# A change to a kernel

A Trainium2 kernel in Tile. Each change is traced through the code before it is run; then its result is given, and at the end why.

## The inputs

From the reference program:

~~~python
kernel_name = 'mk_decoder_preln_d4_seqx_r8_5da453'
~~~

The reference program's inputs, by name, type and shape:

~~~text
x: float32 [32, 128, 128]
ctx_1024: float32 [32, 128, 128]
mask_BxS2_ik0: int32 [32, 128]
mask_BxSxS2_fk0: float32 [32, 128, 128]
L0_attn_in_proj_w: float32 [800, 128]
L0_attn_conv_w: float32 [512, 4]
L0_attn_conv_b: float32 [512]
L0_attn_dt_bias: float32 [32]
L0_attn_A_log: float32 [32]
L0_attn_D_skip: float32 [32]
L0_attn_norm_w: float32 [256]
L0_attn_out_proj_w: float32 [128, 256]
L0_attn_ln_w: float32 [128]
L0_attn_ln_b: float32 [128]
L0_xattn_Wq1: float32 [128, 512]
L0_xattn_Wk1: float32 [128, 512]
L0_xattn_Wv1: float32 [128, 512]
L0_xattn_Wk2: float32 [128, 512]
L0_xattn_Wv2: float32 [128, 512]
L0_xattn_Wo: float32 [512, 128]
L0_xattn_bo: float32 [128]
L0_ffn_gate_w: float32 [16, 128]
L0_ffn_gate_bias: float32 [16]
L0_ffn_Wg: float32 [16, 64, 128]
L0_ffn_Wu: float32 [16, 64, 128]
L0_ffn_Wd: float32 [16, 128, 64]
L0_ffn_Ws_g: float32 [128, 128]
L0_ffn_Ws_u: float32 [128, 128]
L0_ffn_Ws_d: float32 [128, 128]
L1_attn_Wc_down: float32 [128, 64]
L1_attn_Wq_up: float32 [64, 128]
L1_attn_Wkv_up: float32 [64, 16]
L1_attn_Wc_proj: float32 [128, 128]
L1_xattn_Wq: float32 [128, 128]
L1_xattn_bq: float32 [128]
L1_xattn_Wk: float32 [128, 128]
L1_xattn_bk: float32 [128]
L1_xattn_Wv: float32 [128, 128]
L1_xattn_bv: float32 [128]
L1_xattn_Wo: float32 [128, 128]
L1_xattn_bo: float32 [128]
L1_ffn_rw1: float32 [128, 128]
L1_ffn_rb1: float32 [128]
L1_ffn_rw2: float32 [128, 8]
L1_ffn_rb2: float32 [8]
L1_ffn_ew1: float32 [8, 128, 256]
L1_ffn_eb1: float32 [8, 256]
L1_ffn_ew2: float32 [8, 256, 128]
L1_ffn_eb2: float32 [8, 128]
L2_attn_wq: float32 [128, 128]
L2_attn_bq: float32 [128]
L2_attn_wk: float32 [128, 128]
L2_attn_bk: float32 [128]
L2_attn_wv: float32 [128, 128]
L2_attn_bv: float32 [128]
L2_xattn_wq: float32 [128, 128]
L2_xattn_wk: float32 [128, 128]
L2_xattn_wv: float32 [128, 128]
L2_xattn_fc_w: float32 [128, 128]
L2_xattn_fc_b: float32 [128]
L2_xattn_rel_table: float32 [511, 16]
L2_ffn_Wr: float32 [128, 8]
L2_ffn_Wu: float32 [7, 128, 512]
L2_ffn_Wg: float32 [7, 128, 512]
L2_ffn_Wd: float32 [7, 512, 128]
L2_ffn_Wu_s: float32 [128, 512]
L2_ffn_Wg_s: float32 [128, 512]
L2_ffn_Wd_s: float32 [512, 128]
L3_attn_key_param: float32 [1, 32, 128]
L3_attn_Wq: float32 [128, 128]
L3_attn_bq: float32 [128]
L3_attn_Wk: float32 [128, 128]
L3_attn_bk: float32 [128]
L3_attn_Wv: float32 [128, 128]
L3_attn_bv: float32 [128]
L3_attn_Wo: float32 [128, 128]
L3_attn_bo: float32 [128]
L3_xattn_Wout: float32 [128, 128]
L3_xattn_bout: float32 [128]
L3_ffn_weight_q: int8 [128, 128]
L3_ffn_weight_scale: float32 [128]
L3_ffn_bias: float32 [128]
~~~

## The kernel

This version passes the check below. Parts that the changes do not touch are left out, as marked.

~~~python
from contextlib import ExitStack
import numpy as np
import concourse.bacc as bacc
import concourse.bass as bass
import concourse.tile as tile
from concourse import mybir
from concourse.bass_utils import run_bass_kernel_spmd
F32 = mybir.dt.float32
BF16 = mybir.dt.bfloat16
I32 = mybir.dt.int32
I8 = mybir.dt.int8
AF = mybir.ActivationFunctionType
# ... lines 13 to 15 left out
B, S, D = 32, 128, 128
VALS = 6
CBLS = 4
HALF = B * S // 2
G = 8
J = 4
UNIT = 1536
EPS = 1e-5
# ... lines 24 to 26 left out
        self.at, self.parts, self.n = {}, [], 0
# ... lines 28 to 30 left out
        self.at[name] = (a.shape[0], self.n, a.shape[1])
        self.parts.append(a)
        self.n += a.shape[1]
    def array(self, rows=128):
# ... lines 35 to 38 left out
    def view(self, t, name, rows=None):
        r, c, n = self.at[name]
        return t[0 : rows or r, c : c + n]
def constants():
# ... lines 43 to 62 left out
    c.add("nhalf", np.full((128, 4), -0.5))
# ... lines 64 to 72 left out
def layout(i):
    first, small, rows, wide = Columns(), Columns(), Columns(), Columns()
    w = i["L0_attn_in_proj_w"].T
    first.add("zd", np.concatenate([w[:, :256], w[:, 768:]], 1))
    first.add("xbc", w[:, 256:768])
    first.add("out", split(i["L0_attn_out_proj_w"].T))
# ... lines 79 to 81 left out
    first.add("D", split(np.repeat(i["L0_attn_D_skip"], 8)[:, None]))
# ... lines 83 to 95 left out
    for name in ("L2_attn_bv", "L3_attn_bv"):
        rows.add(name, i[name][None])
# ... lines 98 to 104 left out
    for name in ("Wq", "Wk", "Wv", "Wo"):
        w = i["L1_xattn_" + name].T
        small.add("x1_" + name, w)
        small.add("a3_" + name, i["L3_attn_" + name])
    for name in ("wq", "wk", "wv"):
        small.add("a2_" + name, i["L2_attn_" + name].T)
        w = i["L2_xattn_" + name].T
        small.add("x2_" + name, w)
    small.add("x2_fc", i["L2_xattn_fc_w"].T)
    small.add("f2_Wr", i["L2_ffn_Wr"])
    small.add("a3_kp", i["L3_attn_key_param"][0].T)
    small.add("x3_W", i["L3_xattn_Wout"].T)
# ... lines 117 to 123 left out
    small.add("f0_gate", i["L0_ffn_gate_w"].T)
    small.add("f0_sg", i["L0_ffn_Ws_g"].T)
    small.add("f0_su", i["L0_ffn_Ws_u"].T)
    small.add("f0_sd", i["L0_ffn_Ws_d"].T)
# ... lines 128 to 136 left out
    up = i["L1_ffn_ew1"].transpose(1, 0, 2).reshape(128, 2048)
    down = split(i["L1_ffn_ew2"].reshape(2048, 128))
    unit(up[:, :1024])
    unit(up[:, 1024:], down[:, :512])
    unit(down[:, 512:])
    shared = (i["L2_ffn_Wu_s"], i["L2_ffn_Wg_s"], split(i["L2_ffn_Wd_s"]))
    unit(*shared)
    experts = [(i["L2_ffn_Wu"][e], i["L2_ffn_Wg"][e], split(i["L2_ffn_Wd"][e])) for e in range(7)] + [shared]
    experts = np.concatenate([np.concatenate(parts, 1) for parts in experts], 0)
    return first, small, wide, rows, np.concatenate(units, 1), experts
class Ordered:
# ... lines 148 to 151 left out
    def __getattr__(self, name):
        f = getattr(self.engine, name)
        def call(*args, **kwargs):
            d = f(*args, **kwargs)
            if self.kept:
                if self.last is not None:
                    info = mybir.DependencyInfo(mybir.DependencyClass.NoSync, mybir.DependencyReason.DATA)
                    self.tc.add_manual_dep(d.ins, self.last.name, info, reason="the order of the program")
                self.last = d.ins
            return d
        return call
def program(ctx, tc, cols, x, ctxt, mask, drop, dfirst, dsmall, dwide, drows, dunits, dexperts, dconst, drel, dwq, out):
    nc = tc.nc
    V, A, T = (Ordered(tc, engine) for engine in (nc.vector, nc.scalar, nc.tensor))
    P, SY = nc.gpsimd, nc.sync
    cfirst, csmall, cwide, crows, cconst = cols
    const = ctx.enter_context(tc.tile_pool(name="const", bufs=1))
    units = ctx.enter_context(tc.tile_pool(name="units", bufs=4))
    big = ctx.enter_context(tc.tile_pool(name="big", bufs=1))
    mid = ctx.enter_context(tc.tile_pool(name="mid", bufs=1))
    sm = ctx.enter_context(tc.tile_pool(name="sm", bufs=4))
    dram = ctx.enter_context(tc.tile_pool(name="dram", bufs=1, space=bass.MemoryType.DRAM))
    pp = ctx.enter_context(tc.tile_pool(name="pp", bufs=2, space=PSUM))
    def ps(shape=(128, 512), dtype=F32):
        return pp.tile(list(shape), dtype, tag="ps", name="ps", bufs=2)
    def two(shape=(128, 2, 512)):
        return pp.tile(list(shape), F32, tag="two", name="two", bufs=2)
# ... lines 179 to 184 left out
    def gmid(shape=(128, 512), dtype=F32):
        return mid.tile(list(shape), dtype, tag="gmid", name="gmid", bufs=10)
    def bmid(shape=(128, 512)):
        return mid.tile(list(shape), F32, tag="bmid", name="bmid", bufs=5)
    def small(*shape):
        n = int(np.prod(shape))
        return sm.tile([128, *shape], F32, tag=f"s{n}", name="s", bufs=4 if n < 128 else 2)
    def follow(*engines):
        for e in (V, A, T):
            e.keep(e in engines)
    def mm(o, lhsT, rhs, start=True, stop=True):
        T.matmul(o, lhsT=lhsT, rhs=rhs, start=start, stop=stop)
    def turn_over(o, t):
        T.transpose(o, t, ident)
# ... lines 199 to 206 left out
    def evac(o, p):
        turn[0] ^= 1
        if turn[0]:
            A.copy(o, p)
# ... lines 211 to 213 left out
    K = {n: cconst.view(cs, n) for n in cconst.at}
    ident = K["ident"]
    xg = []
    for i in range(G):
        t = const.tile([128, J, D], F32, name=f"x{i}")
        SY.dma_start(out=t, in_=x[i * J : i * J + J].rearrange("b s d -> s b d"))
        xg.append(t)
# ... lines 221 to 229 left out
    A.dma_start(out=ws, in_=dsmall)
# ... lines 231 to 234 left out
    U = {}
    def load_units(*which):
        for u in which:
            t = units.tile([128, UNIT], F32, tag="unit", name=f"u{u}")
            SY.dma_start(out=t, in_=dunits[:, u * UNIT : (u + 1) * UNIT])
            U[u] = t
    ones1 = K["ones"][0:1, :]
    ones4 = K["ones4"]
# ... lines 243 to 245 left out
    V.tensor_copy(identb, ident)
    causal, acausal = (const.tile([128, n], BF16, name=name) for n, name in ((128, "causal"), (64, "acausal")))
    V.tensor_copy(causal, K["causal"])
# ... lines 249 to 254 left out
    def load_ctx(i):
        t = gmid((128, J, D))
# ... lines 257 to 264 left out
    def norm(src, o, by=None, by2=None):
        st, mv, rs = small(J, 6), small(J, 2), small(J)
        for j in range(J):
            V.bn_stats(st[:, j, :], src[:, j, :])
        for j in range(J):
            V.bn_aggr(mv[:, j, :], st[:, j, :])
        if by is not None:
            P.tensor_tensor(rs, mv[:, :, 1], by2, ALU.mult)
            P.tensor_scalar(rs, rs, EPS, None, ALU.add)
        else:
            P.tensor_scalar(rs, mv[:, :, 1], EPS, None, ALU.add)
        P.tensor_tensor(rs, rs, K["nhalf"], ALU.pow)
        if by is not None:
            P.tensor_tensor(rs, rs, by, ALU.mult)
        for j in range(J):
            V.tensor_scalar(o[:, j, :], src[:, j, :], mv[:, j, 0:1], rs[:, j : j + 1], ALU.subtract, ALU.mult)
    def norm_act(src, o):
        st, mv, rs, sh = small(J, 6), small(J, 2), small(J), small(J)
        for j in range(J):
            V.bn_stats(st[:, j, :], src[:, j, :])
        for j in range(J):
            V.bn_aggr(mv[:, j, :], st[:, j, :])
        V.tensor_scalar(rs, mv[:, :, 1], EPS, None, ALU.add)
        P.tensor_tensor(rs, rs, K["nhalf"], ALU.pow)
        yield
        V.scalar_tensor_tensor(sh, mv[:, :, 0], -1.0, rs, ALU.mult, ALU.mult)
        for j in range(J):
            A.activation(o[:, j, :], src[:, j, :], AF.Identity, bias=sh[:, j : j + 1], scale=rs[:, j : j + 1])
        yield
    def layernorm_act(i):
        xn = mid.tile([128, J, D], F32, tag="xn", name="xn", bufs=2)
        steps = norm_act(xg[i], xn)
        next(steps)
        yield
        next(steps)
        xnT = mid.tile([128, 512], F32, tag="xnT", name="xnT", bufs=2)
        transposed(xn, xnT, A.copy)
        yield xnT
    def layernorm(i, xn=None, xnT=None):
        if xn is None:
            xn = mid.tile([128, J, D], F32, tag="xn", name="xn", bufs=2)
            xnT = mid.tile([128, 512], F32, tag="xnT", name="xnT", bufs=2)
        norm(xg[i], xn)
        transposed(xn, xnT, A.copy)
        return xn, xnT
    def normed(i):
        xn = mid.tile([128, J, D], F32, tag="xn", name="xn", bufs=2)
        st, mv, rs = small(J, 6), small(J, 2), small(J)
        for j in range(J):
            V.bn_stats(st[:, j, :], xg[i][:, j, :])
        for j in range(J):
            V.bn_aggr(mv[:, j, :], st[:, j, :])
        P.tensor_scalar(rs, mv[:, :, 1], EPS, None, ALU.add)
        P.tensor_tensor(rs, rs, K["nhalf"], ALU.pow)
        for j in range(J):
            P.tensor_scalar(xn[:, j, :], xg[i][:, j, :], mv[:, j, 0:1], rs[:, j : j + 1], ALU.subtract, ALU.mult)
        return xn
    def turned_over(xn):
        xnT = mid.tile([128, 512], F32, tag="xnT", name="xnT", bufs=2)
        return transposed(xn, xnT, A.copy)
    def add_x(i, p):
        V.tensor_tensor(xg[i], xg[i], p, ALU.add)
    def add_out(i, oT):
        o = bmid()
        evac(o, oT)
        p = ps((128, J, 128))
# ... lines 331 to 349 stand in the diff
            V.tensor_copy(part, w)
            if n < 2:
                V.tensor_tensor(w, w, part, ALU.subtract)
    def part_tiles():
        tiles = [sm.tile([128, J, 128], BF16, tag="cbl", name="wparts", bufs=CBLS) for _ in range(2)]
        for t in tiles:
            P.memset(t, 0.0)
        return tiles
    def part_weights(t, cw, e):
        parts3(cw, [t[:, :, n * e : n * e + e] for n in range(3)])
        return t
    def by_expert(t):
        p = ps((128, 512), BF16)
        for j in range(J):
            T.transpose(p[:, j * 128 : (j + 1) * 128], t[:, j, :], identb)
        o = gmid((128, 512), BF16)
        V.tensor_copy(o, p)
        return o
    def picks(e):
        f, o = small(e), mid.tile([128, e], BF16, tag="pick", name="pick", bufs=1)
        V.tensor_tensor(f, ident[:, 0:e], ident[:, e : 2 * e], ALU.add)
        V.tensor_tensor(o, f, ident[:, 2 * e : 3 * e], ALU.add)
        return o
    def expand_keys(w, src, bias=None):
        o = gbig((128, 4, 512))
        p, k = ps(), bmid()
        mm(p, w, src)
        if bias is None:
            A.copy(k, p)
        else:
            A.activation(k, p, AF.Identity, bias=bias)
        for n in range(4):
            P.tensor_scalar(o[:, n, :], k, K["n4"][:, n : n + 1], None, ALU.mult)
        return o
# ... lines 384 to 391 left out
    def attention16(*layers):
        held, probs, turned, outs, ahead = {}, {}, {}, {}, {}
        groups = len(layers) * G
        def scores(n):
            g, j = n // J, n % J
            _, scale, extra, _, _, rel, own = layers[g // G]
            qT, keys = held[g]["q"], held[g]["k"]
            cols_j = slice(j * 128, (j + 1) * 128)
            nm = small(16)
            pr = probs[n] = bbig((128, 16, 128))
            halves = [two((128, 2, 4, 128)) for _ in range(2)]
            terms = [extra(g % G, j, r) for r in range(4)]
            for r in range(4):
                rows = slice(32 * r, 32 * r + 32)
                mm(halves[r // 2][:, r % 2], qT[rows, cols_j], keys[rows, :, cols_j], True, not terms[r])
# ... lines 407 to 410 left out
            for half in range(2):
                src = halves[half].rearrange("p r n k -> p (r n) k")
                eight = slice(8 * half, 8 * half + 8)
                if rel is not None:
# ... lines 415 to 419 left out
                if joint:
                    at = slice(4 * joint[0], 4 * joint[-1] + 4)
                    heads = slice(8 * half + at.start, 8 * half + at.stop)
                    V.tensor_tensor(pr[:, heads, :], src[:, at, :], bc(nm[:, heads], 2, 128), ALU.subtract)
                for r in range(2):
                    if own[2 * half + r]:
                        heads = slice(8 * half + 4 * r, 8 * half + 4 * r + 4)
                        V.tensor_scalar(nm[:, heads], nm[:, heads], -scale, None, ALU.mult)
            def exponentials(half):
                joint = [r for r in range(2) if not own[2 * half + r]]
                if joint:
                    heads = slice(8 * half + 4 * joint[0], 8 * half + 4 * joint[-1] + 4)
# ... lines 432 to 438 left out
        def transposes(n, half):
            if half == 0:
                turned[n] = bbig((128, 16, 128))
            for r in (2 * half, 2 * half + 1):
# ... lines 443 to 445 left out
                A.copy(turned[n][:, 4 * r : 4 * r + 4, :], t)
            if half:
                probs.pop(n)
        def weighted(n):
            g, j = n // J, n % J
            values, prT = held[g]["v"], turned.pop(n)
            if j == 0:
                outs[g] = gmid()
            yd = acc((128, 2, 128))
            for side in range(2):
                for k in range(4):
                    for r in range(4):
                        mm(yd[32 * r : 32 * r + 32, side], ones4[:, k * 32 : k * 32 + 32] if side else values(j, r, k),
# ... lines 459 to 464 left out
        def step(g):
            if g < groups:
# ... lines 467 to 469 left out
                next(ahead[g], None)
        def lead():
            for _ in range(5):
# ... lines 473 to 480 left out
        def run(others, then):
            follow(T, A, V)
            for n in range(groups * J + 2):
                go_round(n, others, then)
            follow()
        def go_round(n, others, then):
# ... lines 487 to 499 left out
            if g + 1 >= groups or (j == 3 and g + 2 == groups):
                next(then, None)
# ... lines 502 to 507 left out
            next(others, None)
# ... lines 509 to 512 left out
    def project(i, yT, wo, bo):
# ... lines 514 to 516 left out
        if bo is not None:
            P.tensor_tensor(xg[i], xg[i], bc(bo, 1, J), ALU.add)
        add_x(i, p)
    def linearT(w, src, bias=None, scale=1.0):
        p = ps()
        mm(p, w, src)
        o = gmid()
        if bias is not None:
# ... lines 525 to 528 left out
    def head_values(src, w, bv):
        p, f = ps((128, J, 128)), bmid((128, J, 128))
        for j in range(J):
            mm(p[:, j], src[:, j * 128 : (j + 1) * 128], w)
        A.copy(f, p)
        tiles = []
        for j in range(J):
            v, fj = values_tile(), f[:, j].rearrange("p (r n e) -> p r n e", r=4, n=4)
            if bv is None:
# ... lines 538 to 542 left out
    def layer0(lead):
# ... lines 544 to 546 left out
        for b in range(2):
            block = W0["out"][:, b * 128 : b * 128 + 128]
            V.tensor_scalar(block, block, W0["norm_w"][:, b : b + 1], None, ALU.mult)
        V.tensor_scalar(W0["D"], W0["D"], 0.25, None, ALU.mult)
        kept = [gbig((128, 2, 1024)) for _ in range(3)]
# ... lines 552 to 555 left out
        for n in range(2):
            t = kept[0][:, n].rearrange("p (j s r c) -> p j s r c", j=J, s=2, r=4)
            for token, side, at in ((0, 0, 0), (64, 0, 8), (0, 1, 16)):
                one = bc(bc(ident[:, token : token + 1], 1, J), 2, 4)
                P.tensor_copy(t[:, :, side, :, at : at + 8], one.to_broadcast([128, J, 4, 8]))
# ... lines 561 to 565 left out
        norms, zs, convs, dts, fronts, mids, sums, offs, outs, late = {}, {}, {}, {}, {}, {}, {}, {}, {}, {}
        def conv(g, c):
            p, x = ps((128, J, 128)), bmid((128, J, 128))
            mm(flat(p), W0["xbc"][:, c * 128 : (c + 1) * 128], norms[g])
            A.copy(x, p)
            yield
            o = gmid((128, J, 128))
# ... lines 573 to 584 left out
        def gate(g, b):
            p, z, t = ps((128, J, 128)), mid.tile([128, J, 128], F32, tag="val", name="z", bufs=VALS), bmid((128, J, 128))
            mm(flat(p), W0["zd"][:, b * 128 : b * 128 + 128], norms[g])
            A.copy(z, p)
# ... lines 589 to 593 left out
        def normalize(src, o, by=None, by2=None):
            st, mv, rs, sh = small(J, 6), small(J, 2), small(J), small(J)
            for j in range(J):
                V.bn_stats(st[:, j, :], src[:, j, :])
            for j in range(J):
                V.bn_aggr(mv[:, j, :], st[:, j, :])
            if by is not None:
                V.tensor_tensor(rs, mv[:, :, 1], by2, ALU.mult)
                V.tensor_scalar(rs, rs, EPS, None, ALU.add)
            else:
                V.tensor_scalar(rs, mv[:, :, 1], EPS, None, ALU.add)
            P.tensor_tensor(rs, rs, K["nhalf"], ALU.pow)
            yield
            if by is not None:
                V.tensor_tensor(rs, rs, by, ALU.mult)
            V.scalar_tensor_tensor(sh, mv[:, :, 0], -1.0, rs, ALU.mult, ALU.mult)
            yield
            for j in range(J):
                A.activation(o[:, j, :], src[:, j, :], AF.Identity, bias=sh[:, j : j + 1], scale=rs[:, j : j + 1])
            yield
        def entry(g):
            xn = mid.tile([128, J, D], F32, tag="xn", name="xn", bufs=2)
            for _ in normalize(xg[g], xn):
                yield
            P.tensor_tensor(xg[g], xg[g], xn, ALU.add)
            norms[g] = transposed(xn, mid.tile([128, 512], F32, tag="xnT", name="xnT", bufs=2), A.copy)
            yield
        def decays(g):
            xnT, side = norms[g], sides[g % 2]
# ... lines 623 to 646 left out
        def first(n):
            i, j = n // J, n % J
            side, B, C = sides[i % 2], convs[i, 2], convs[i, 3]
# ... lines 650 to 672 left out
        def second(n):
            _, _, cbl, right = fronts[n]
# ... lines 675 to 677 left out
            for r in range(4):
                rows = slice(32 * r, 32 * r + 24)
# ... lines 680 to 688 left out
        def third(n):
# ... lines 690 to 694 left out
            for b in range(2):
                for k in range(4):
                    for r in range(4):
                        for ch in range(2):
                            rows = slice(64 * ch, 64 * ch + 64)
# ... lines 700 to 708 left out
        def joined(g):
# ... lines 710 to 715 left out
                    V.scalar_tensor_tensor(y[:, :, at], convs[g, b][:, :, at], W0["D"][:, b : b + 1], sums[g][ch][:, b], ALU.mult, ALU.add)
# ... lines 717 to 737 left out
            rs, r2 = small(J), small(J)
            V.tensor_scalar(rs, msp, 1.0 / 256, 1e-5, ALU.mult, ALU.add)
            V.reciprocal(r2, rs)
            P.tensor_tensor(rs, rs, K["nhalf"], ALU.pow)
# ... lines 742 to 843 left out
    def layer1():
# ... lines 845 to 874 left out
        def scores(n, c2):
# ... lines 876 to 880 left out
            for c in (2 * c2, 2 * c2 + 1):
                for half in range(2):
                    rows = slice(64 * half, 64 * half + 64)
# ... lines 884 to 990 left out
    def layer2():
        wg, wu, wd = U[2], U[3], U[4]
        heads = {}
        def front(i):
# ... lines 995 to 1022 left out
            sel = first_k(sf, 16, 4)
            V.tensor_tensor(sel, sel, sc, ALU.mult)
            tot = small(J)
# ... lines 1026 to 1029 left out
            V.tensor_tensor(sel, sel, bc(tot, 2, 16), ALU.mult)
            P.tensor_tensor(xg[i], xg[i], xn, ALU.add)
            heads[i] = xnT, part_weights(wparts[i % 2], sel, 16)
            yield
        def run(then):
            pick = gmid((128, 16, 64), BF16)
# ... lines 1036 to 1039 left out
        def group(i, cwT, pick, then):
            xnT = heads.pop(i)[0]
            oT = acc()
            def up(c):
                block = slice(c * 128, (c + 1) * 128)
                pa = two()
                ph, pu = pa[:, 0], pa[:, 1]
                mm(ph, wg[:, block] if c < 8 else W["f0_sg"], xnT)
                mm(pu, wu[:, block] if c < 8 else W["f0_su"], xnT)
                h = bmid()
                A.activation(h, ph, AF.Silu)
# ... lines 1051 to 1056 left out
            h = up(0)
            for c in range(9):
                block = slice(c * 128, (c + 1) * 128)
                nxt = up(c + 1) if c < 8 else None
                mm(oT, wd[:, block] if c < 8 else W["f0_sd"], h, c == 0, c == 8)
                h = nxt
                if c == 0 and i + 1 < G:
                    for _ in front(i + 1):
                        pass
                if c > 1 and i + 1 == G:
                    next(then, None)
            if i + 1 < G:
                cwT = by_expert(heads[i + 1][1])
            add_out(i, oT)
            return cwT
        return front(0), run
    def layer3():
        def before(i, h):
# ... lines 1075 to 1080 left out
            lat = gmid((64, 512))
            A.copy(lat, p[0:64, :])
# ... lines 1083 to 1095 left out
            A.copy(f, pv)
# ... lines 1097 to 1099 left out
    def layer4():
        masks = {}
        V.tensor_scalar(W["L1_xattn_bq"], W["L1_xattn_bq"], 8**-0.5, None, ALU.mult)
        def before(i, h):
            mi = gmid((128, J * S), I32)
# ... lines 1105 to 1107 left out
            mb = masks[i] = gmid((128, J * S), BF16)
# ... lines 1109 to 1116 left out
        def extra(i, j, r):
            row = slice(32 * r, 32 * r + 1)
            return ((onesb[row, :], bc(masks[i][row, j * S : (j + 1) * S], 1, 4), True),)
        return before, 1.0, extra, W["x1_Wo"], WW["L1_xattn_bo"], None, (0, 0, 0, 1)
    def layer5():
        heads = {}
        def front(i):
# ... lines 1124 to 1126 left out
            else:
                xn = mid.tile([128, J, D], F32, tag="xn", name="xn", bufs=2)
                norm(xg[i], xn)
# ... lines 1130 to 1135 left out
            hT = gmid()
            if i == 0:
                t = bmid()
# ... lines 1139 to 1142 left out
            else:
                A.activation(hT, p, AF.Silu, bias=W["L1_ffn_rb1"])
# ... lines 1145 to 1150 left out
            sel = first_k(l, 8, 2)
            V.tensor_reduce(m, l, AX.X, ALU.max)
            V.tensor_tensor(l, l, bc(m, 2, 8), ALU.subtract)
            A.activation(l, l, AF.Exp)
            V.tensor_tensor(sel, sel, l, ALU.mult)
            V.tensor_reduce(m, sel, AX.X, ALU.add)
            V.reciprocal(m, m)
            V.tensor_tensor(sel, sel, bc(m, 2, 8), ALU.mult)
            P.tensor_tensor(xg[i], xg[i], xn, ALU.add)
            heads[i] = xnT, part_weights(wparts[i % 2], sel, 8)
            yield
        def setup():
            pick = picks(8)
            eb2 = W["f1_eb2"]
            eb2_rest, eb2_parts = bmid((128, 128)), gmid((128, 3, 128), BF16)
# ... lines 1166 to 1169 left out
        def lead():
            yield from front(0)
            setup()
            yield
        def run(first, then):
            ups = [U[5][:, e * 128 : (e + 1) * 128] for e in range(8)] + [U[6][:, e * 128 : (e + 1) * 128] for e in range(8)]
            downs = [U[6][:, 1024 + e * 128 : 1152 + e * 128] for e in range(4)]
            downs += [U[7][:, e * 128 : (e + 1) * 128] for e in range(12)]
# ... lines 1178 to 1186 left out
        def group(i, wT, ups, downs, pick, eb2_parts, others):
            xnT = heads.pop(i)[0]
            oT = acc()
            def up(e):
                pw = ps()
                mm(pw, bc(pick[:, e], 1, 128), wT)
                pa = two()
                hs = []
                for c in range(2 * e, 2 * e + 2):
                    ph = pa[:, c % 2]
                    mm(ph, ups[c], xnT)
                    h = bmid()
                    A.activation(h, ph, AF.Silu, bias=W["f1_eb1"][:, c : c + 1])
# ... lines 1200 to 1202 left out
            hs = up(0)
            for e in range(8):
                nxt = up(e + 1) if e < 7 else None
# ... lines 1206 to 1208 left out
                if e == 0 and i + 1 < G:
                    for _ in front(i + 1):
                        pass
                else:
                    for steps in others:
                        next(steps, None)
# ... lines 1215 to 1218 left out
            add_out(i, oT)
            return wT
        def one_head(i):
            xn, xnT = gmid((128, J, D)), gmid()
            norm(xg[i], xn)
            yield
            transposed(xn, xnT, A.copy)
# ... lines 1226 to 1232 left out
            v = gmid((128, J, 128))
            A.copy(v, pv)
            yield
            s = acc((128, J, 128))
            for j in range(J):
                cols_j = slice(j * 128, (j + 1) * 128)
                mm(s[:, j, :], qT[:, cols_j], kT[:, cols_j])
            m, rec = small(J), small(J)
            pr, prT = gmid((128, J, 128)), gmid()
            V.tensor_reduce(m, s, AX.X, ALU.max)
            V.tensor_tensor(pr, s, bc(m, 2, 128), ALU.subtract)
# ... lines 1244 to 1247 left out
            transposed(pr, prT, A.copy)
# ... lines 1249 to 1252 left out
            for j in range(J):
                V.scalar_tensor_tensor(xg[i][:, j, :], o[:, j, :], rec[:, j : j + 1], xg[i][:, j, :], ALU.mult, ALU.add)
# ... lines 1255 to 1272 left out
        first2, third = (big.tile([128, n, 2048], BF16, tag="bbig", name="rels", bufs=4) for n in (2, 1))
        rels = [first2[:, 0], first2[:, 1], third[:, 0]]
        yield
        parts3(flat(rel), rels)
        for c in range(4):
            yield
            p = ps()
            for n in range(3):
                mm(p, flip, rels[n][:, c * 512 : c * 512 + 512], n == 0, n == 2)
            evac(flat(turned[:, 4 * c : 4 * c + 4]), p)
    def layer8(side):
        N = G // 2
        TOKENS = (256, 128)[side]
        TILES = (HALF + 7 * (TOKENS - 1)) // TOKENS
        E = D + 1
        xs = dram.tile([TILES * TOKENS + HALF, E], F32, name=f"xs{side}", tag=f"xs{side}")
        ys = dram.tile([HALF + TILES * TOKENS, D], F32, name=f"ys{side}", tag=f"ys{side}")
        xs_rows = xs[0 : TILES * TOKENS].rearrange("(p n) e -> p n e", p=128)
        rows = TILES * TOKENS // 128
        number = small(rows)
        V.tensor_scalar(number[:, 0:1], K["row"], float(rows), float(HALF), ALU.mult, ALU.add)
        V.tensor_scalar(number, K["count"][:, 0:rows], number[:, 0:1], None, ALU.add)
        part = rows // 2
        for a in range(0, rows, part):
            empty = bbig((128, part, E))
            P.memset(empty, 0.0)
            V.tensor_copy(empty[:, :, D].bitcast(I32), number[:, a : a + part])
            SY.dma_start(out=xs_rows[:, a : a + part], in_=empty)
            if a == 0:
                SY.dma_start(out=ys[0:HALF].rearrange("(p n) d -> p n d", p=128), in_=empty[:, 0:1, 0:D].to_broadcast([128, HALF // 128, D]))
        xn_all = bbig((128, N, J, E))
        own = small(N * J)
        V.tensor_scalar(own, K["count"][:, 0 : N * J], 128.0, K["row"], ALU.mult, ALU.add)
        V.tensor_copy(xn_all.rearrange("p n j e -> p (n j) e")[:, :, D].bitcast(I32), own)
# ... lines 1307 to 1315 stand in the diff
                sums["l"] = acc((128, N * J, 8))
            for j in range(J):
                mm(sums["l"][:, i * J + j, :], xnTs[i][:, j * 128 : (j + 1) * 128], W["f2_Wr"])
        def route():
            lg = sums.pop("l")
            l, m = bmid((128, N * J, 8)), small(N * J)
# ... lines 1322 to 1344 stand in the diff
            V.tensor_scalar(nt, nt, rnd, rnd, ALU.add, ALU.subtract)
# ... lines 1346 to 1391 stand in the diff
            P.indirect_dma_start(out=w, out_offset=None, in_=dexperts,
                                 in_offset=bass.IndirectOffsetOnAxis(ap=wrow[:, t : t + 1], axis=0))
            ins[t] = w
        def rows(t):
            xt = sm.tile([128, half, E], F32, tag="cbl", name="xt", bufs=CBLS)
            SY.dma_start(out=xt, in_=xs[t * TOKENS : t * TOKENS + TOKENS].rearrange("(a p) e -> p a e", p=128))
            at = sm.tile([128, half], I32, tag="at", name="at", bufs=8)
            P.tensor_copy(at, xt[:, :, D].bitcast(I32))
            ins[t] = ins[t], xt, at
        def up(t):
            w, xt, at = ins.pop(t)
            p = ps((128, TOKENS))
            for a in range(half):
                T.transpose(p[:, a * 128 : a * 128 + 128], xt[:, a, 0:D], ident)
            xT = mid.tile([128, TOKENS], F32, tag="val", name="xT", bufs=VALS)
            A.copy(xT, p)
            hs = []
            for c2 in range(2):
                pa = two((128, 2, 2, TOKENS))
                for part in range(2):
                    for c in range(2):
                        block = slice(part * 512 + (2 * c2 + c) * 128, part * 512 + (2 * c2 + c) * 128 + 128)
                        mm(pa[:, part, c], w[:, block], xT)
                h = mid.tile([128, 2, TOKENS], F32, tag="val", name="h", bufs=VALS)
                A.activation(h, pa[:, 1], AF.Silu)
                V.tensor_tensor(h, h, pa[:, 0], ALU.mult)
                hs.append(h)
            mids[t] = w, hs, at
        def down(t):
            w, hs, at = mids.pop(t)
            p = acc((128, half, D))
            for a in range(half):
                for c in range(4):
                    mm(p[:, a], hs[c // 2][:, c % 2, a * 128 : a * 128 + 128], w[:, 1024 + c * 128 : 1152 + c * 128], c == 0, c == 3)
            yt = sm.tile([128, half, D], F32, tag="dts", name="yt", bufs=2)
            A.copy(yt, p)
            for a in range(half):
                d = P.indirect_dma_start(out=ys, out_offset=bass.IndirectOffsetOnAxis(ap=at[:, a : a + 1], axis=0), in_=yt[:, a],
                                         in_offset=None)
                tc.add_to_no_dep_group(f"results{side}", d.ins)
                tc.declare_no_dep(d.ins, group=f"results{side}", reason="every row has a place of its own")
        def collect(i):
            got = gmid((128, J, D))
            SY.dma_start(out=got, in_=ys[i * J * S : (i + 1) * J * S].rearrange("(j s) d -> s j d", s=S))
            g = side * N + i
            for j in range(J):
                V.scalar_tensor_tensor(xg[g][:, j, :], got[:, j], ww2[:, i * J + j : i * J + j + 1], xg[g][:, j, :], ALU.mult, ALU.add)
        def pieces():
            xTs, pas, hs, ps_x, ps_y, ats = {}, {}, {}, {}, {}, {}
            def early(k):
                if 0 <= k - 2 < TILES:
                    h = hs[k - 2] = mid.tile([128, 4, TOKENS], F32, tag="val", name="h", bufs=VALS)
                    A.activation(h, pas[k - 2][1][:, 1], AF.Silu)
                if 0 <= k - 1 < TILES:
                    xT = xTs[k - 1] = mid.tile([128, TOKENS], F32, tag="val", name="xT", bufs=VALS)
                    A.copy(xT, ps_x.pop(k - 1))
                if 0 <= k - 4 < TILES:
                    yt = sm.tile([128, D], F32, tag="dts", name="yt", bufs=2)
                    A.copy(yt, ps_y.pop(k - 4))
                    d = P.indirect_dma_start(out=ys, out_offset=bass.IndirectOffsetOnAxis(ap=ats.pop(k - 4), axis=0), in_=yt, in_offset=None)
                    tc.add_to_no_dep_group(f"results{side}", d.ins)
                    tc.declare_no_dep(d.ins, group=f"results{side}", reason="every row has a place of its own")
            def late(k):
                if k + 3 < TILES:
                    load(k + 3)
                if k + 3 == TILES:
                    load_units(8)
                if k + 2 < TILES:
                    rows(k + 2)
                if 0 <= k - 2 < TILES:
                    w, pa = pas[k - 2]
                    V.tensor_tensor(hs[k - 2], hs[k - 2], pa[:, 0], ALU.mult)
                if 0 <= k - 3 < TILES:
                    w, _ = pas.pop(k - 3)
                    h = hs.pop(k - 3)
                    p = ps_y[k - 3] = acc((128, D))
                    for c in range(4):
                        mm(p, h[:, c], w[:, 1024 + c * 128 : 1152 + c * 128], c == 0, c == 3)
                if 0 <= k - 1 < TILES:
                    w, _, at = ins.pop(k - 1)
                    ats[k - 1] = at
                    xT, pa = xTs.pop(k - 1), two((128, 2, 4, TOKENS))
                    for part in range(2):
                        for c in range(4):
                            mm(pa[:, part, c], w[:, part * 512 + c * 128 : part * 512 + c * 128 + 128], xT)
                    pas[k - 1] = w, pa
                if k < TILES:
                    p = ps_x[k] = ps((128, TOKENS))
                    T.transpose(p, ins[k][1][:, 0, 0:D], ident)
            blocks = [(i, c) for i in range(N) for c in range(4)]
            ps_h, h_s, outs, ps_o = {}, {}, {}, {}
            def early_shared(k):
                if 0 <= k - 1 < len(blocks):
                    h = h_s[k - 1] = mid.tile([128, 512], F32, tag="val", name="h", bufs=VALS)
                    A.activation(h, ps_h[k - 1][:, 1], AF.Silu)
                if 0 <= k - 3 < len(blocks) and blocks[k - 3][1] == 3:
                    o = outs[k - 3] = mid.tile([128, 512], F32, tag="val", name="h", bufs=VALS)
                    A.copy(o, sums.pop(blocks[k - 3][0]))
            def late_shared(k):
                if 0 <= k - 1 < len(blocks):
                    V.tensor_tensor(h_s[k - 1], h_s[k - 1], ps_h.pop(k - 1)[:, 0], ALU.mult)
                if k - 4 in ps_o:
                    add_x(side * N + blocks[k - 4][0], ps_o.pop(k - 4))
                if k - 3 in outs:
                    o, p = outs.pop(k - 3), ps((128, J, 128))
                    for j in range(J):
                        T.transpose(p[:, j, :], o[:, j * 128 : (j + 1) * 128], ident)
                    ps_o[k - 3] = p
                if 0 <= k - 2 < len(blocks):
                    i, c = blocks[k - 2]
                    if c == 0:
                        sums[i] = acc()
                    mm(sums[i], U[8][:, 1024 + c * 128 : 1152 + c * 128], h_s.pop(k - 2), c == 0, c == 3)
                if k < len(blocks):
                    i, c = blocks[k]
                    pa = ps_h[k] = two()
                    for part in range(2):
                        mm(pa[:, part], U[8][:, part * 512 + c * 128 : part * 512 + c * 128 + 128], xnTs[i])
                    if c == 3:
                        xnTs.pop(i)
                if k - 2 == len(blocks) - 1:
                    U.pop(8)
            for k in range(TILES + 4):
                yield lambda k=k: early(k), lambda k=k: late(k)
            for k in range(len(blocks) + 4):
# ... lines 1517 to 1548 stand in the diff
            if t + 3 < TILES:
                load(t + 3)
            if t + 2 < TILES:
                rows(t + 2)
            if t + 1 < TILES:
# ... lines 1554 to 1560 stand in the diff
        for i in range(N):
            collect(i)
        def start():
            load2(0)
            load2(1)
            load2(2)
            rows2(0)
            rows2(1)
        beside.append(start)
        beside.extend(pieces())
    def layer9():
        p = ps()
        mm(p[:, 0:32], W["a3_Wk"], W["a3_kp"])
        kf = const.tile([128, 32], F32, name="kf")
        A.activation(kf, p[:, 0:32], AF.Identity, bias=W["L3_attn_bk"])
        kb = const.tile([128, 16, 32], F32, name="kb")
        V.tensor_tensor(kb, bc(kf, 1, 16), bc(K["hm16"], 2, 32), ALU.mult)
        kf4 = const.tile([128, 4, 32], F32, name="kf4")
        V.tensor_copy(kf4, bc(kf, 1, 4))
        p = ps((128, 128))
        mm(p, flat(kf4), W["a3_Wv"], True, False)
        mm(p, ones1, WR["L3_attn_bv"], False, True)
        vb = const.tile([128, 4, 4, 8], F32, name="vb")
        for c in range(4):
            V.tensor_tensor(vb[:, c], p[:, 32 * c : 32 * c + 32].rearrange("p (h e) -> p h e", h=4), bc(K["m4"], 2, 8), ALU.mult)
        zs, ordered = {}, {}
        def scores(i):
            steps = norm_turned(i, WW["L3_attn_bo"])
            next(steps)
            yield
            next(steps)
            yield
            xnT = next(steps)
            yield
# ... lines 1595 to 1597 left out
            for part in range(2):
                p = two()
# ... lines 1600 to 1606 left out
        def sort(i, n):
# ... lines 1608 to 1611 left out
            if d < p:
                A.copy(b[:, :, 0:d], a[:, :, 0:d])
                A.copy(b[:, :, 2 * p - d :], a[:, :, 2 * p - d :])
# ... lines 1615 to 1620 left out
        def attend(i):
            z, top, sTs, aTs = zs[i], ordered[i], {}, {}
            def turn_top(c):
                t = ps()
                for j in range(J):
                    T.transpose(t[:, j * 128 : (j + 1) * 128], top[:, j * 512 + c * 128 : j * 512 + c * 128 + 128], ident)
                sTs[c] = bmid()
                A.activation(sTs[c], t, AF.Identity, bias=K["minus"])
            def lower(c):
                tau, m, sT = small(J, 4), acc((128, J, 4, 32)), sTs.pop(c)
                for j in range(J):
                    mm(m[:, j].rearrange("p h k -> p (h k)"), sT[:, j * 128 : (j + 1) * 128], K["means"])
                V.tensor_reduce(tau, m, AX.X, ALU.max)
                part = z[:, :, c * 128 : c * 128 + 128].rearrange("p j (h k) -> p j h k", k=32)
                P.tensor_tensor(part, part, bc(tau, 3, 32), ALU.subtract)
            def turn_z(c):
                t = ps()
                for j in range(J):
                    T.transpose(t[:, j * 128 : (j + 1) * 128], z[:, j, c * 128 : (c + 1) * 128], ident)
                aTs[c] = bmid()
# ... lines 1641 to 1662 left out
            yT = gmid()
            A.copy(yT, yT_ps)
            yield
            by = yT.rearrange("p (n l) -> p l n", l=16)
            rows = gbig((32, 16, 16, 8))
            for c in range(0, 4, 2):
                t = two((32, 8, 128))
                for n in range(8):
                    T.transpose(t[:, n, :], by[:, 4 * c + n, :], ident)
                A.copy(rows[:, :, 4 * c : 4 * c + 8, :], t.rearrange("p l (h e) -> p h l e", h=16))
                yield
            t = ps((128, 16, J, 8))
            for h in range(16):
                T.transpose(t[:, h].rearrange("p j l -> p (j l)"), rows[:, h].rearrange("p l e -> p (l e)"), ident[0:32, 0:32])
            yT = gmid((128, J, 16, 8))
            for j in range(J):
                A.copy(yT[:, j], t[:, :, j])
# ... lines 1680 to 1685 left out
        for _ in scores(0):
            pass
        rest, total = [*queue], len(queue)
        done = {}
        def go(key):
# ... lines 1691 to 1693 left out
            next(done[key], None)
# ... lines 1695 to 1706 left out
        follow(T, A, V)
        for slot, (i, n, todo) in enumerate(schedule):
            if slot == G * 15:
                follow()
# ... lines 1711 to 1724 left out
    def norm_turned(i, bo):
        xn, xnT = (mid.tile(shape, F32, tag=tag, name=tag, bufs=2) for shape, tag in (([128, J, D], "xn"), ([128, 512], "xnT")))
        steps = norm_act(xg[i], xn)
        next(steps)
        yield
        next(steps)
        P.tensor_tensor(xg[i], xg[i], bc(bo, 1, J), ALU.add)
        yield
        transposed(xn, xnT, A.copy)
        yield xnT
    def layer10(i):
        E = P if i < G - 1 else V
        c, dm = load_ctx(i), gmid((128, J, D))
        SY.dma_start(out=dm, in_=drop[i * J : i * J + J].rearrange("b q k -> q b k"))
        steps = norm_turned(i, WW["L3_xattn_bout"])
        next(steps)
        yield
        next(steps)
        yield
        xnT = next(steps)
        yield
        s = ps((128, J, 128))
        for j in range(J):
            cols_j = slice(j * 128, (j + 1) * 128)
            mm(s[:, j, :], xnT[:, cols_j], ctxT[i][:, cols_j])
        m, den, rec = small(J), small(J), small(J)
        pr = bmid((128, J, 128))
# ... lines 1752 to 1761 left out
        prT = bmid()
        transposed(pr, prT, A.copy)
        yield
        o = ps()
        for j in range(J):
            cols_j = slice(j * 128, (j + 1) * 128)
            mm(o[:, cols_j], c[:, j, :], prT[:, cols_j])
        yT = gmid()
        A.copy(yT, o)
# ... lines 1771 to 1774 left out
        for j in range(J):
            V.scalar_tensor_tensor(xg[i][:, j, :], p[:, j, :], rec[:, j : j + 1], xg[i][:, j, :], ALU.mult, ALU.add)
        yield
    def layer11(i):
        rnd = 1.5 * 2.0**23
        E = P if i < G - 1 else V
        xn = mid.tile([128, J, D], F32, tag="xn", name="xn", bufs=2)
        steps = norm_act(xg[i], xn)
        next(steps)
        yield
        next(steps)
        P.tensor_tensor(xg[i], xg[i], bc(WW["qbias"], 1, J), ALU.add)
        yield
        am, inv = small(J), small(J)
        V.tensor_reduce(am, xn, AX.X, ALU.max, apply_absolute_value=True)
# ... lines 1790 to 1792 left out
        q, qb = bmid((128, J, D)), gmid((128, J, D), BF16)
# ... lines 1794 to 1796 left out
        E.tensor_scalar(qb, q, rnd, rnd, ALU.add, ALU.subtract)
        yield
        t = ps((128, 512), BF16)
        for j in range(J):
            T.transpose(t[:, j * 128 : (j + 1) * 128], qb[:, j, :], identb)
        qT = gmid((128, 512), BF16)
        A.copy(qT, t)
        yield
        p = ps((128, J, 128))
        o = bmid((128, J, D))
# ... lines 1807 to 1810 left out
        V.tensor_tensor(xg[i], xg[i], o, ALU.add)
        SY.dma_start(out=out[i * J : i * J + J].rearrange("b s d -> s b d"), in_=xg[i])
# ... lines 1813 to 1832 left out
def kernel(**inputs):
    i = {k: np.asarray(v) for k, v in inputs.items()}
    first, small, wide, rows, units, experts = layout(i)
# ... lines 1836 to 1862 left out
~~~

## The check

Each version is built for the chip and then run in the instruction-level simulator with its race detector on. The run must end, and the outputs must be finite and agree with the reference within bounds. A version can fail by a data race, a semaphore race, a deadlock, NaN or inf, wrong values, a read of memory that it has not written, or a refusal by the build. The simulator fills memory that was never written with NaN and refuses most reads of bytes that still belong to an earlier tile. Tile gives a tile its slot at its first write; tiles of one tag take their slots in the order in which the code first writes them, while other ready work may be reordered; a deadlock over slots is found when the kernel is built. The race detector takes semaphore waits and drains, with what follows from them, as order. Queue order serves between TensorE's matmuls and transposes, except in the row-tile case below; on another engine it does not order a compute instruction's write after an earlier compute instruction's read, whatever the distance. It also counts as data races, when nothing orders them, two engines on one PSUM bank and 32-partition quadrant, reads included; two matmuls from different row tiles of one tiling mode into one bank and quadrant; and two Pool instructions in which different Q7 cores both read or both write the same 16 partitions, the cores being counted from each operand's start partition. A wait on an engine's compute instruction covers its earlier compute instructions. Most reads of SBUF or PSUM bytes last written under another tensor's name are refused, padding included.

## Change 1, to the kernel above

~~~diff
--- before.py
+++ after.py
@@ -331,19 +331,27 @@
         for j in range(J):
             T.transpose(p[:, j, :], o[:, j * 128 : (j + 1) * 128], ident)
         add_x(i, p)
-    def first_k(v, e, k, sel=None, n=J):
+    def first_k_steps(v, e, k, sel, n):
         tile_of = bmid if n * e * e <= 512 else bbig
         gt, eq = tile_of((128, n, e, e)), tile_of((128, n, e, e))
         other, own = bc(v, 2, e), bc(v, 3, e)
         V.tensor_tensor(gt, other, own, ALU.is_gt)
+        yield
         V.tensor_tensor(eq, other, own, ALU.is_equal)
+        yield
         tri = bc(K[f"tri{e}"], 1, n).rearrange("p a (i j) -> p a i j", i=e)
         V.tensor_tensor(eq, eq, tri, ALU.mult)
+        yield
         V.tensor_tensor(gt, gt, eq, ALU.add)
         rank = small(n, e)
-        sel = small(n, e) if sel is None else sel
+        yield
         V.tensor_reduce(rank, gt, AX.X, ALU.add)
         V.tensor_scalar(sel, rank, k - 0.5, None, ALU.is_lt)
+        yield
+    def first_k(v, e, k, sel=None, n=J):
+        sel = small(n, e) if sel is None else sel
+        for _ in first_k_steps(v, e, k, sel, n):
+            pass
         return sel
     def parts3(w, parts):
         for n, part in enumerate(parts):
@@ -1307,9 +1315,22 @@
         ssel = sm.tile([128, N * J, 8], F32, tag="ssel", name="ssel", bufs=2)
         ww2, pos = (sm.tile([128, N * J], dtype, tag=name, name=name, bufs=2) for name, dtype in (("ww2", F32), ("pos", I32)))
         wrow = sm.tile([128, TILES], I32, tag="wrow", name="wrow", bufs=2)
-        xnTs, sums, ins, mids = {}, {}, {}, {}
+        xnTs, sums, ins, mids, norms, blocks = {}, {}, {}, {}, {}, {}
         def ready(i):
             norm(xg[side * N + i], xn_all[:, i, :, 0:D])
+        def ready_first(i):
+            x, (st, mv, rs) = xg[side * N + i], (small(J, 6), small(J, 2), small(J))
+            for j in range(J):
+                V.bn_stats(st[:, j, :], x[:, j, :])
+            for j in range(J):
+                V.bn_aggr(mv[:, j, :], st[:, j, :])
+            V.tensor_scalar(rs, mv[:, :, 1], EPS, None, ALU.add)
+            P.tensor_tensor(rs, rs, K["nhalf"], ALU.pow)
+            norms[i] = mv, rs
+        def ready_second(i):
+            x, (mv, rs) = xg[side * N + i], norms.pop(i)
+            for j in range(J):
+                V.tensor_scalar(xn_all[:, i, j, 0:D], x[:, j, :], mv[:, j, 0:1], rs[:, j : j + 1], ALU.subtract, ALU.mult)
         def gate(i):
             xnTs[i] = transposed(xn_all[:, i, :, 0:D], gmid(), A.copy)
             if i == 0:
@@ -1322,23 +1343,27 @@
             V.tensor_reduce(m, lg, AX.X, ALU.max)
             V.tensor_tensor(l, lg, bc(m, 2, 8), ALU.subtract)
             A.activation(l, l, AF.Exp)
+            yield
             V.tensor_reduce(m, l, AX.X, ALU.add)
             V.reciprocal(m, m)
             V.tensor_tensor(l, l, bc(m, 2, 8), ALU.mult)
-            first_k(l, 8, 1, ssel, N * J)
+            yield
+            yield from first_k_steps(l, 8, 1, ssel, N * J)
             V.tensor_scalar(l, l, 2.0, None, ALU.mult)
             V.tensor_tensor(l, ssel, l, ALU.mult)
             V.tensor_reduce(ww2, l[:, :, 0:7], AX.X, ALU.add)
+            yield
         def place():
             flat_sel = ssel.rearrange("p c e -> p (c e)")
             p = ps((128, 2, N * J * 8))
             mm(p[:, 0], K["upper"], flat_sel)
             mm(p[:, 1], K["ones"], flat_sel)
-            tot, ends, keep8 = (bmid((128, 8, N * J)) for _ in range(3))
+            tot, ends, keep8 = (gmid((128, 8, N * J)) for _ in range(3))
             V.tensor_copy(tot, p[:, 1].rearrange("p (c e) -> p e c", e=8))
             P.memset(keep8, 1.0)
             P.memset(keep8[:, :, 0:1], 0.0)
             V.tensor_tensor_scan(flat(ends), flat(keep8), flat(tot), 0.0, ALU.mult, ALU.add)
+            yield
             rnd = 1.5 * 2.0**23
             nt, bt = small(8), small(8)
             V.tensor_scalar(nt, ends[:, :, N * J - 1], TOKENS / 2 - 0.5, 1.0 / TOKENS, ALU.add, ALU.mult)
@@ -1346,46 +1371,59 @@
             below = small(8, 8)
             V.tensor_tensor(below, bc(nt, 1, 8), K["tri8"].rearrange("p (i j) -> p i j", i=8), ALU.mult)
             V.tensor_reduce(bt, below, AX.X, ALU.add)
+            yield
             V.tensor_tensor(ends, ends, tot, ALU.subtract)
             first = small(8)
             V.tensor_scalar(first, bt, float(TOKENS), -1.0, ALU.mult, ALU.add)
             V.memset(first[:, 7:8], TILES * TOKENS - 1.0)
             V.tensor_tensor(ends, ends, bc(first, 2, N * J), ALU.add)
-            spot = bmid((128, N * J, 8))
+            spot = gmid((128, N * J, 8))
             V.tensor_tensor(spot, p[:, 0].rearrange("p (c e) -> p c e", e=8), ends.rearrange("p e c -> p c e"), ALU.add)
             V.tensor_tensor(spot, spot, ssel, ALU.mult)
+            yield
             posf = small(N * J)
             V.tensor_reduce(posf, spot, AX.X, ALU.add)
             V.tensor_copy(pos, posf)
+            yield
             V.tensor_tensor(bt, bt, nt, ALU.add)
-            past = bmid((128, TILES, 7))
+            past = gmid((128, TILES, 7))
             V.tensor_tensor(past, bc(K["count"][:, 0:TILES], 2, 7), bc(bt[:, 0:7], 1, TILES), ALU.is_ge)
             ef = small(TILES)
             V.tensor_reduce(ef, past, AX.X, ALU.add)
             V.tensor_scalar(ef, ef, 6.0, 128.0, ALU.min, ALU.mult)
             V.tensor_tensor(wrow, ef, K["row"].to_broadcast([128, TILES]), ALU.add)
+            yield
         def send(c):
             at = bass.IndirectOffsetOnAxis(ap=pos[:, c : c + 1], axis=0)
             d = P.indirect_dma_start(out=xs, out_offset=at, in_=xn_all[:, c // J, c % J, :], in_offset=None)
             tc.add_to_no_dep_group(f"rows{side}", d.ins)
             tc.declare_no_dep(d.ins, group=f"rows{side}", reason="every token has a row of its own")
-        def shared(i, c):
+        def shared_up(i, c):
+            block = slice(c * 128, (c + 1) * 128)
+            pa = two()
+            mm(pa[:, 0], U[8][:, 0:512][:, block], xnTs[i])
+            mm(pa[:, 1], U[8][:, 512:1024][:, block], xnTs[i])
+            blocks[i, c] = pa, bmid()
+            A.activation(blocks[i, c][1], pa[:, 1], AF.Silu)
+        def shared_gate(i, c):
+            pa, h = blocks[i, c]
+            V.tensor_tensor(h, h, pa[:, 0], ALU.mult)
+        def shared_down(i, c):
+            _, h = blocks.pop((i, c))
             if c == 0:
                 sums[i] = acc()
-            w8 = U[8]
-            block = slice(c * 128, (c + 1) * 128)
-            pa = two()
-            mm(pa[:, 0], w8[:, 0:512][:, block], xnTs[i])
-            mm(pa[:, 1], w8[:, 512:1024][:, block], xnTs[i])
-            h = bmid()
-            A.activation(h, pa[:, 1], AF.Silu)
-            V.tensor_tensor(h, h, pa[:, 0], ALU.mult)
-            mm(sums[i], w8[:, 1024:1536][:, block], h, c == 0, c == 3)
+            mm(sums[i], U[8][:, 1024:1536][:, c * 128 : (c + 1) * 128], h, c == 0, c == 3)
             if c == 3:
-                add_out(side * N + i, sums.pop(i))
                 xnTs.pop(i)
+                o = sums["o"] = bmid()
+                A.copy(o, sums.pop(i))
                 if i == N - 1:
                     U.pop(8)
+        def shared_add(i):
+            o, p = sums.pop("o"), ps((128, J, 128))
+            for j in range(J):
+                T.transpose(p[:, j, :], o[:, j * 128 : (j + 1) * 128], ident)
+            add_x(side * N + i, p)
         half = TOKENS // 128
         def load(t):
             w = units.tile([128, UNIT], F32, tag="unit", name="we")
@@ -1517,32 +1555,53 @@
                 yield lambda k=k: early_shared(k), lambda k=k: late_shared(k)
             for i in range(N):
                 yield lambda: None, lambda i=i: collect(i)
-        return ready, gate, route, place, send, shared, load, rows, up, down, collect, TILES, pieces
+        shared = shared_up, shared_gate, shared_down, shared_add
+        return (ready, ready_first, ready_second), gate, route, place, send, shared, load, rows, up, down, collect, TILES, pieces
     beside = []
     def layer8_first():
         N = G // 2
         ready, gate, route, place, send, shared, load, rows, up, down, collect, TILES, _ = layer8(0)
         ready2, gate2, route2, place2, send2, _, load2, rows2, *_, pieces = layer8(1)
+        shared_up, shared_gate, shared_down, shared_add = shared
         for i in range(N):
-            ready(i)
+            ready[0](i)
             gate(i)
-        route()
-        place()
-        for i in range(N):
-            ready2(i)
-        for c in range(N * J):
-            send(c)
-        load(0)
-        load(1)
-        load(2)
-        rows(0)
-        rows(1)
-        for i in range(N):
-            for c in range(4):
-                shared(i, c)
+        def pieces_of_routing():
+            for i in range(N):
+                ready2[1](i)
+                yield
+            yield from route()
+            yield from place()
+            load(0)
+            load(1)
+            load(2)
+            for c in range(N * J):
+                send(c)
+            rows(0)
+            rows(1)
+            for i in range(N):
+                ready2[2](i)
+                yield
+        routing = pieces_of_routing()
+        blocks = [(i, c) for i in range(N) for c in range(4)]
+        follow(T, A, V)
+        for k in range(len(blocks) + 2):
+            if k < len(blocks):
+                shared_up(*blocks[k])
+            next(routing, None)
+            if k > 1 and blocks[k - 2][1] == 3:
+                shared_add(blocks[k - 2][0])
+            if k and k <= len(blocks):
+                shared_down(*blocks[k - 1])
+            if k < len(blocks):
+                shared_gate(*blocks[k])
+        for _ in routing:
+            pass
+        follow()
         for i in range(N):
             gate2(i)
-        route2()
+        for _ in route2():
+            pass
         later = [lambda c=c: send2(c) for c in range(N * J)]
         up(0)
         for t in range(TILES):
@@ -1554,7 +1613,8 @@
                 up(t + 1)
             down(t)
             if t == 0:
-                place2()
+                for _ in place2():
+                    pass
             for _ in range(2 if t > 1 else 0):
                 if later:
                     later.pop(0)()
~~~

### Trace

1. The diff, hunk by hunk.
 - `first_k` becomes the generator `first_k_steps` (five yields) plus a wrapper. It uses `gt`, `eq` and `rank`.
 - `layer8` gains the dicts `norms` and `blocks`, and `ready_first`/`ready_second`. These split the norm into statistics (`st`, `mv`, `rs` from `small`) and a later application to `xn_all`.
 - `route` and `place` become generators. `tot`, `ends`, `keep8`, `spot` and `past` move from tag `bmid` (5 slots) to `gmid` (10 slots).
 - `shared` splits into `shared_up`, `shared_gate`, `shared_down` and `shared_add`, with `two`, `bmid` and `acc` tiles alive over more than one step.
 - The return value carries tuples for `ready` and `shared`.
 - `layer8_first` runs an interleaved loop of `len(blocks) + 2` trips under `follow(T, A, V)`.
 - `route2()` and `place2()` are drained by loops.

2. `first_k`. The wrapper allocates `sel`, which is a symbolic tile, and drains the steps. In `first_k_steps` the instructions and their order match the old ones. For side 0, n=16 and e=8 give 1024 > 512, so `gt` and `eq` are `bbig`, and `rank` is `small(16, 8)`, n=128, tag `s128`, two slots. Old callers see the same work.

3. Trip numbers of the new loop. N = 8 // 2 = 4, so `blocks` has 16 entries and k runs 0 to 17, with one `next(routing, None)` per trip.
 - k=0..3: `ready2[1](i)` for i=0..3. The tuple is `(ready, ready_first, ready_second)`, so index 1 is `ready_first`.
 - k=4: `route` up to the Exp. k=5: sum, reciprocal, product.
 - k=6..10: the five pieces of `first_k_steps`. k=11: `ww2`.
 - k=12: `place` through the scan. k=13: `nt`, `bt`, `below`. k=14: `first`, `spot`. k=15: `posf`, `pos`. k=16: `past`, `ef`, `wrow`.
 - k=17: loads, sends, rows, then `ready2[2](0)`. The other three `ready_second` calls come from `for _ in routing: pass`, still before `follow()`.

4. PSUM in the loop. `place` holds `p = ps(...)` from k=12 to its last read at k=14. `shared_add` takes a `ps` at k=5, 9, 13 and 17. At k=13 two `ps` tiles live in two slots. `add_x` at k=13 releases one with no need of a third. `two()` at trip k needs the slot of trip k-2, whose gate was issued at k-2, so two slots serve. `acc` holds `sums["l"]` until k=4 and `sums[0]` from k=1. `sums[1]` comes only at k=5, after `A.copy(o, sums.pop(i))` at k=4. The definition of `acc` is in left-out lines, so its slot count stays open; two would be enough.

5. `bmid`, five slots. At k=5: `l` from `route`, `h` of block 4, `h` of block 5 and `o` make four. Is `gmid` overfull? `xnTs` holds at most 4, plus `tot`, `ends`, `keep8`, `spot`, `past`: nine of ten. Neither tag blocks.

6. Data flow of the shared expert. `shared_down` at k reads the `h` that `shared_gate` multiplied at k-1. `xnTs.pop(i)` comes at c==3 in `shared_down`, one trip after the last `shared_up` of that i. `U.pop(8)` falls at k=16, after the last `shared_up` at k=15. Names resolve; `pieces` has its own `blocks`.

7. The `small` tiles. The helper reads `n = int(np.prod(shape))` and `tag=f"s{n}"` with `bufs=4 if n < 128 else 2`. The tag depends on the product only. `ready_first` takes `small(J, 6)` (tag `s24`), `small(J, 2)` (tag `s8`) and `small(J)` (tag `s4`). `st` dies at once. `mv` and `rs` are kept by `norms[i] = mv, rs` and are read again in `ready_second`: `V.tensor_scalar(xn_all[:, i, j, 0:D], x[:, j, :], mv[:, j, 0:1], rs[:, j : j + 1], ...)`. After k=3 the four `mv` tiles hold all four `s8` slots, and the four `rs` hold all four `s4` slots.

8. Does anything take `s8` or `s4` before `ready_second`? `route` uses `small(N * J)`, which is `s16`, and `s128`. In `shared_*` no `small` appears, so `s4` is not asked for. In `place`, however, `nt, bt = small(8), small(8)` has n=8, tag `s8`. The first write, `V.tensor_scalar(nt, ends[:, :, N * J - 1], ...)` at k=13, is the fifth `s8` tile and needs the slot of `mv` for i=0. `bt` and `first = small(8)` need three in all.

9. Can that slot be released earlier by reordering? Its release depends on all accessors of that `mv`, which include the four V instructions of `ready_second(0)`, traced at k=17. `follow(T, A, V)` keeps V: each call adds `add_manual_dep(d.ins, self.last.name, ...)`, so `ready_second(0)` is chained behind every earlier V instruction, the write of `nt` among them. The body of `keep` is left out, but the `if self.kept:` branch shows what it turns on. The result is: `nt` waits for the release of `mv` 0, that release waits for `ready_second(0)`, and that waits on the chain for `nt`. No other V instruction between them reads or frees `mv`.

10. In the old order `ready2(i)` ran the whole `norm` after `place()`, each `mv` dying at once, so `nt`, `bt` and `first` found slots. The second side's `place2` runs later with no held `mv`, and would be unaffected.

11. Remaining places. `ready_first` puts `pow` on Pool with `rs` and `nhalf` in SBUF, operand kinds `norm` already uses. `send` reads `pos`, complete at k=15. `ready_second` writes `xn_all` of side 1, whose column D was written at `layer8(1)`, so the bytes have an owner.

12. Weighing. The slot cycle on `s8` is certain on every schedule, because both the slot need and the V chain are fixed in the trace, and it is met while slots are given out at build, before any value exists. The other tags fit. The forecast is a deadlock found by the build.

Verdict before the run: it deadlocks (chance of passing: 4 in 100).

### Result

The version deadlocked.

~~~text
DeadlockException: Deadlock detected!
Tile s_22120 (needed by I-22122, InstTensorScalarPtr from kernel.py::155) is waiting for a slot of tag 's8' of pool 'sm' (bufs=4); all of that tag's slots are held by s_21928, s_21947, s_21968, s_21988.
If the tiles on a line above must be live at the same time, raise bufs= for their tag or give some of them another tag.
  line 1919, in kernel: with tile.TileContext(nc) as tc, ExitStack() as ctx:
~~~

## Trying a fix

Steps 7 to 9 found this fault. `s_22120` is `nt`, the first `s8` tile of `place`; `s_21928`, `s_21947`, `s_21968` and `s_21988` are the four `mv` tiles of `ready_first`, which fill `bufs=4` until `ready_second`. They need a tag of their own with four slots.

~~~diff
--- before.py
+++ after.py
@@ -1320,5 +1320,6 @@
             norm(xg[side * N + i], xn_all[:, i, :, 0:D])
         def ready_first(i):
-            x, (st, mv, rs) = xg[side * N + i], (small(J, 6), small(J, 2), small(J))
+            x, st, rs = xg[side * N + i], small(J, 6), small(J)
+            mv = sm.tile([128, J, 2], F32, tag="mvheld", name="mv", bufs=4)
             for j in range(J):
                 V.bn_stats(st[:, j, :], x[:, j, :])
~~~

Only `ready_first` takes the new tag, four times, so its four tiles fit and `nt`, `bt` and `first` find three of four `s8` slots. The four `rs` still fill `s4`, but nothing printed asks for `s4` before `ready_second`. The tag adds 4 x 32 = 128 bytes per partition; the SBUF total rests partly on left-out lines. A fault hidden behind the deadlock is the other risk, though the counts of the remaining tags fit. Chance of passing: 87 in 100.

The patched version was refused by the build.

~~~text
ValueError: Not enough space for pool "sm" with 16.3125 kb per partition, max_allocated=0 in MemoryType.SB. There was 16.25 kb per partition left
  Pool allocated at kernel.py:172
  line 1920, in kernel: with tile.TileContext(nc) as tc, ExitStack() as ctx:
~~~

### A second try, on top of the first

The first try's cause is neither shown wrong nor confirmed: the build stopped on space before it gave out slots, so the patch fell short. Pool `sm` needs 16.3125 kb and 16.25 kb is left. The tag `mvheld` had added 4 x 32 bytes, 0.125 kb, so without it `sm` needs 16.1875 kb and only 64 bytes are spare. This repair takes slots that exist. `mv` goes back to `small(J, 2)`, and `nt`, `bt` and `first` use eight columns each of `small(16)` tiles, tag `s16`, four slots. The other `s16` tiles here are the two `own`, done inside `layer8`, `m` of `route`, last read at k=5, and `posf`, written at k=15 after the last read of `first` at k=14. Three are live at once. Moving `mv` to `s16` instead would block `m`.

~~~diff
--- before.py
+++ after.py
@@ -1320,6 +1320,5 @@
             norm(xg[side * N + i], xn_all[:, i, :, 0:D])
         def ready_first(i):
-            x, st, rs = xg[side * N + i], small(J, 6), small(J)
-            mv = sm.tile([128, J, 2], F32, tag="mvheld", name="mv", bufs=4)
+            x, (st, mv, rs) = xg[side * N + i], (small(J, 6), small(J, 2), small(J))
             for j in range(J):
                 V.bn_stats(st[:, j, :], x[:, j, :])
@@ -1367,5 +1366,5 @@
             yield
             rnd = 1.5 * 2.0**23
-            nt, bt = small(8), small(8)
+            nt, bt = small(16)[:, 0:8], small(16)[:, 0:8]
             V.tensor_scalar(nt, ends[:, :, N * J - 1], TOKENS / 2 - 0.5, 1.0 / TOKENS, ALU.add, ALU.mult)
             V.tensor_scalar(nt, nt, rnd, rnd, ALU.add, ALU.subtract)
@@ -1375,5 +1374,5 @@
             yield
             V.tensor_tensor(ends, ends, tot, ALU.subtract)
-            first = small(8)
+            first = small(16)[:, 0:8]
             V.tensor_scalar(first, bt, float(TOKENS), -1.0, ALU.mult, ALU.add)
             V.memset(first[:, 7:8], TILES * TOKENS - 1.0)
~~~

No printed request for `s8` remains between the four `mv` and `ready_second`, and no tag grows, so `sm` returns to the size that fitted. In `s16` at most three tiles are live, against four slots, on both sides. Only the eight written columns are read, so the unwritten half brings no NaN. The shapes that `bc` sees are unchanged. What is left is a fault that the deadlock hid, in `gmid` or PSUM slots, or a race. Chance of passing: 88 in 100.

The patched version passed the check.

The run confirms that the slots suffice and that the race detector finds nothing; it was not run on a chip. It confirms the space account too, since `sm` fits again without `mvheld`. The patch cures the fault, adds no manual dependency and gives up no part of the change; `nt`, `bt` and `first` now wait for slots of `s16` instead. The four `rs` still fill `s4` until `ready_second`, so a `small(J)` written on V between would close the same cycle. That place needs no mending now.

## Why change 1 failed

The rule is Tile's slot rule together with the printed manual dependency: a tile's first write waits for the release of a slot, a release depends on all accessors of its tile, and under `follow(T, A, V)` no V accessor may move ahead of an earlier V instruction.

In the passing kernel `ready2(i)` ran the whole norm after `place()`, so no `mv` was held across it.

On a chip. The build stops while the instructions are being ordered, so no program exists and nothing reaches a chip.

The trace in hindsight. Steps 7 to 9 decided it, and they hold. Step 9 rested on the left-out body of `keep`; the deadlock fits its reading. Step 4 left the slot count of `acc` open, but the patched version keeps the same `acc` use and passes. The recounts hold: `shared_add` on trips 5, 9, 13 and 17, `place` from trip 12 to 16, and four `bmid` tiles on trip 5.

To carry over. When a routine is split so that its small tiles stay live across other code, compute the tag of each held tile and see that the slots left over serve the tiles of that tag first written before the release, above all when the tag comes only from the element count and the engine's order is pinned.
